# A change to a kernel

A Trainium2 kernel in raw Bass. Each change is traced through the code before it is run; then its result is given, and at the end why.

## The inputs

From the reference program:

~~~python
kernel_name = 'mk_decoder_postln_d2_seqx_r8_ce7ea5'
~~~

The reference program's inputs, by name, type and shape:

~~~text
x: float32 [4, 256, 256]
ctx_512: float32 [4, 256, 64]
L0_attn_Wqkv: float32 [768, 256]
L0_attn_bqkv: float32 [768]
L0_attn_Wout: float32 [256, 256]
L0_attn_bout: float32 [256]
L0_xattn_W_k: float32 [64, 64]
L0_xattn_b_k: float32 [64]
L0_xattn_ln_gamma: float32 [256]
L0_xattn_ln_beta: float32 [256]
L0_ffn_W_g: float32 [1024, 256]
L0_ffn_W_u: float32 [1024, 256]
L0_ffn_W_d: float32 [256, 1024]
L1_attn_wq: float32 [256, 2048]
L1_attn_bq: float32 [2048]
L1_attn_wkv: float32 [256, 1024]
L1_attn_bkv: float32 [1024]
L1_attn_wo: float32 [2048, 256]
L1_xattn_Wq: float32 [256, 256]
L1_xattn_Wkv_expand: float32 [512, 64]
L1_xattn_Wout: float32 [256, 256]
L1_ffn_gate_w: float32 [16, 256]
L1_ffn_expert_bias: float32 [16]
L1_ffn_w_gate: float32 [16, 128, 256]
L1_ffn_w_up: float32 [16, 128, 256]
L1_ffn_w_down: float32 [16, 256, 128]
L1_ffn_sw_gate: float32 [128, 256]
L1_ffn_sw_up: float32 [128, 256]
L1_ffn_sw_down: float32 [256, 128]
~~~

## The kernel

This version passes the check below. Parts that the changes do not touch are left out, as marked.

~~~python
from contextlib import ExitStack
import numpy as np
import concourse.bass as bass
from concourse import mybir
F32 = mybir.dt.float32
F32R = mybir.dt.float32r
BF16 = mybir.dt.bfloat16
U32 = mybir.dt.uint32
ACT = mybir.ActivationFunctionType
ALU = mybir.AluOpType
AX = mybir.AxisListType
P = 128
B, S, D = 4, 256, 256
TILES = B * S // P
C = D // P
NH, HD = 16, 16
G, QPG, DW = 4, 4, 128
L = 64
FF = 1024
E, I, TOPK = 16, 128, 4
# ... lines 21 to 35 left out
class BankUses:
    def __init__(self):
        self.count = [START, START, START]
        self.turn = 0
        self.of = {}
    def take(self, key):
        n = self.turn
        self.of[key] = (n, self.count[n])
        self.count[n] += 1
        self.turn = (n + 1) % 3
        return self.of[key]
def build(nc, t, stop=6):
    ctx = ExitStack()
    with ctx:
# ... lines 50 to 53 left out
        X = sb("X", [P, TILES, D])
        XT = sb("XT", [P, C, B * S])
# ... lines 56 to 68 left out
        bout = sb("bout", [P, D])
# ... lines 70 to 108 left out
        finv = sb("finv", [P, 2])
        sg = sb("sg", [P, 2, 512])
        pr = sb("pr", [P, 2, 512])
        prT = sb("prT", [P, 2, 2, 512], F32R)
# ... lines 113 to 118 left out
        gw = sb("gw", [P, C, E])
        eb = sb("eb", [P, E])
# ... lines 121 to 124 left out
        iota = sb("iota", [P, E])
        csum = sb("csum", [P, TILES])
        cinv = sb("cinv", [P, TILES])
        cw = sb("cw", [P, TILES, E + 1])
# ... lines 129 to 142 left out
        sc_ = sb("sc_", [P, TILES, E])
        sel = sb("sel", [P, TILES, E])
        eq = sb("eq", [P, TILES, TOPK, E])
        pick = sb("pick", [P, TILES, E])
        cws = sb("cws", [P, TILES, E])
# ... lines 148 to 168 left out
        gread = [sem(f"general{n}_read") for n in range(3)]
# ... lines 170 to 182 left out
        ln_step = [sem(f"ln{q}_step") for q in range(6)]
# ... lines 184 to 204 left out
        e_silu = Steps(sem("e_silu"))
        e_h = Steps(sem("e_hidden"))
        e_hi = Steps(sem("e_hidden_high"))
        e_lo = Steps(sem("e_hidden_low"))
        e_cw = sem("e_cw")
        gu_parts = sem("gate_up_parts")
        down_parts = sem("down_parts")
        stored = sem("stored")
        uses = BankUses()
        LOOP_USES = {3: (0, 16, G - 2, 0), 5: (2, 4, E + 1, 0)}
        base = {}
        def loop_uses(sub):
            first, per, count, after = LOOP_USES[sub]
            base[sub] = list(uses.count)
            for n in range(2):
                uses.count[n] += (first + per * count + after) // 2
        def gk(sub, i, n):
            first, per, _, _ = LOOP_USES[sub]
            before = per // 2 if sub == 3 else 0
            return i * (per // 2) + (base[sub][n % 2] + (first + n) // 2 - before)
        def down_k(v, n=1):
            return v + (base[5][n] + 1)
        def g_take(pe, k, n):
            pe.wait_ge(gread[n], k)
            return pG[n]
        def g_wait(eng, k, n):
            eng.wait_ge(gfull[n], k + 1)
            return pG[n]
        def g_result(eng, k, n):
            eng.wait_ge(gread[n], k + 1)
        def full(eng, *key):
            n, k = uses.of[key]
            return g_wait(eng, k, n), n
        def result(eng, *key):
            n, k = uses.of[key]
            g_result(eng, k, n)
        KINDS = (("first", 0), ("second", 0), ("second", 2))
        narrow_units = [(4 * hg + o, kind) for hg in range(4) for kind, o in KINDS]
        wide_units = [(o, kind) for b in range(B) for kind, o in KINDS]
        UNITS_AT = {0: 0, 3: B * UN, 4: B * UN + G * UW}
        OUTS_AT = {0: 0, 3: B * 2, 4: B * 2 + G * 8}
        def by_head(ap, kind):
            return ap.rearrange("p (h k) -> p h k", h=4 if kind == "first" else 2)
        FIRST_STEP = -13
        WIDE_AT = 66
        WIDE_FROM = 83
        WIDE_READY = 89
        STEPS_END = {0: WIDE_FROM + 34 if stop > 3 else WIDE_READY, 4: (B - 1) * UN + 23}
        FRONT_STEPS = 24
        LAST_AT = {0: 50, 4: 20}
        BATCHES_AT = {0: 0, 4: B}
        def tasks(sub, s):
            return [(b, s - UN * b) for b in range(B)]
        def unit(sub, s):
# ... lines 259 to 268 left out
        SECOND_AT = {"first": WIDE_READY - WIDE_FROM, "middle": 0, "last": 0}
        DELAY = {"first": SECOND_AT["first"] - 1, "middle": 0, "last": 0}
# ... lines 271 to 276 left out
        def wide_projection(phase, k):
            k -= SECOND_AT[phase]
            own = [m for m in range(QPG + 2) if k == max(m - 1, 0)]
            return [("second", m) for m in own] + [("first", m) for m in range(QPG + 2) if k == 11 + m and phase != "last"]
# ... lines 281 to 291 left out
        def wide_use(phase, g, what, m):
            if phase != "middle":
                return uses.of["wide", phase, what, m]
# ... lines 295 to 302 left out
        def after_last_group(eng, sems, phase, g, what, m):
            if phase != "first":
# ... lines 305 to 309 left out
        def _(pe):
# ... lines 311 to 314 left out
            def take(*key):
                n, k = uses.take(key)
                return g_take(pe, k, n), n
            def score_unit(sub, u0, u, b, h0, kind):
# ... lines 319 to 321 left out
                if kind == "first":
# ... lines 323 to 343 left out
            def value_unit(sub, u0, o, o0, u, first, b, h0, kind):
                if first:
# ... lines 346 to 348 left out
                for q in range(4):
                    h, kt = (h0 + q, 0) if kind == "first" else (h0 + q // 2, q % 2)
                    src = probT[:, u % N_PT, q * P:(q + 1) * P]
                    if sub == 3:
                        a = pe.matmul(bank[:, h * P:(h + 1) * P], vw[:, 2 * b + kt, :], src, start=kt == 0,
                                      stop=kind == "first" or kt == 1, skip_group_check=True)
                    else:
                        r, q0 = (h % 8) // 2, 0 if kind == "first" else P
                        a = pe.matmul(bank[32 * r:32 * r + 32, q0:q0 + P], vn[:, b % 2, kt, h, :], src,
                                      start=kind == "first" and h % 2 == 0,
                                      stop=h % 2 == 1 and (kind == "first" or kt == 1), skip_group_check=True)
# ... lines 360 to 366 left out
            def project(sub, b, what):
                if what == "k":
                    result(pe, "xT", sub, b)
# ... lines 370 to 374 left out
                for m in range(2):
# ... lines 376 to 380 left out
                    for c in range(C):
                        a = pe.matmul(bank[:, m * S:(m + 1) * S], w[:, c, w0:w0 + P], XT[:, c, b * S:(b + 1) * S],
                                      start=c == 0, stop=c == 1)
                a.then_inc(gfull[n], 1)
            def project_values(sub, b):
# ... lines 386 to 388 left out
                for q in range(2):
# ... lines 390 to 392 left out
                    else:
                        for c in range(C):
                            a = pe.matmul(bank[:, q * D:(q + 1) * D], XT[:, c, tok:tok + P], wqkv[:, c, 2 * D:3 * D],
# ... lines 396 to 407 left out
            def gated_softmax(b, o):
                bs = slice(b * S, (b + 1) * S)
                if o == 18:
                    if b == 0:
                        pe.wait_ge(ld["ctx"], 16)
                    bank, n = take("kvT", b)
                    pe.matmul(bank[0:L, 0:S], wk[:, :], cx[:, bs], start=True, stop=True).then_inc(gfull[n], 1)
                    bank, n = take("kv", b)
                    for q in range(2):
                        a = pe.matmul(bank[:, q * L:(q + 1) * L], cx[:, b * S + q * P:b * S + (q + 1) * P], wk[:, :],
                                      start=True, stop=True)
                    a.then_inc(gfull[n], 1)
                if o == 20:
                    pe.wait_ge(x_done[0], b + 1)
                    transpose_batch(X[:, 2 * b:2 * b + 2, :], "x1T", b)
                if o == 22:
                    result(pe, "x1T", b)
                    result(pe, "kv", b)
                    bank, n = take("ctx", b)
                    for c in range(C):
                        a = pe.matmul(bank[0:L, 0:S], kv[:, c, :], XT[:, c, bs], start=c == 0, stop=c == 1)
                    a.then_inc(gfull[n], 1)
                if o == 24:
                    result(pe, "ctx", b)
                    result(pe, "kvT", b)
                    bank, n = take("sim", b)
                    for q in range(2):
                        a = pe.matmul(bank[:, q * D:(q + 1) * D], oT[:, q * P:(q + 1) * P], kvT[:, :], start=True, stop=True)
                    a.then_inc(gfull[n], 1)
            def feed_forward(b, o):
                if o == 34:
                    pe.wait_ge(f_step, 11 * b + 11)
                    transpose_batch(xn, "qT", b)
                for at, which in ((36, "gate"), (37, "up")):
                    k = f_unit(o, at)
                    if k is not None:
                        if k == 0:
                            result(pe, "qT", b)
                        if b == 0 and k == 0:
                            pe.wait_ge(signs, 4)
                        bank, n = take(which, b, k)
                        for c in range(C):
                            a = pe.matmul(bank[:, :], qT[:, c, (k // 2) * P:(k // 2 + 1) * P],
                                          sgu[:, 0 if which == "gate" else 1, c, (k % 2) * 512:(k % 2 + 1) * 512],
                                          start=c == 0, stop=c == 1)
                        a.then_inc(gfull[n], 1)
                k = f_unit(o, 39)
                if k is not None:
                    result(pe, "up", b, k)
                    bank, n = take("prT", b, k)
                    for w in range(4):
                        a = pe.transpose(bank[:, w * P:(w + 1) * P], pr[:, k % 2, w * P:(w + 1) * P], ident[:, :])
                    a.then_inc(gfull[n], 1)
                if o in (43, 47):
                    q = (o - 43) // 4
                    pe.wait_ge(signs, 6)
                    for k in (2 * q, 2 * q + 1):
                        result(pe, "prT", b, k)
                    bank, n = take("down", b, q)
                    for w in range(8):
                        for part in range(2):
                            a = pe.matmul(bank[:, 0:D], prT[:, w // 4, part, (w % 4) * P:(w % 4 + 1) * P], wd[:, w, :],
                                          start=w + part == 0, stop=w == 7 and part == 1)
                    a.then_inc(gfull[n], 1)
# ... lines 472 to 482 left out
            def background(sub, s):
                for b, o in tasks(sub, s):
                    if o == -11:
# ... lines 486 to 489 left out
                        transpose_batch(X[:, 2 * b:2 * b + 2, :], "xT", sub, b)
# ... lines 491 to 498 left out
                    if sub == 0 and stop > 1:
                        gated_softmax(b, o)
                    if sub == 0 and stop > 2:
                        feed_forward(b, o)
                    if o == LAST_AT[sub] and stop > (3 if sub == 0 else 5):
                        pe.wait_ge(x_done[2 if sub == 0 else 4], b + 1)
                        transpose_batch(X[:, 2 * b:2 * b + 2, :], "last", sub, b)
# ... lines 506 to 509 left out
                if sub == 0 and stop > 3 and WIDE_AT <= s < WIDE_AT + QPG + 2:
                    n = s - WIDE_AT
                    if n == 0:
                        for b in range(2):
                            result(pe, "last", 0, b)
# ... lines 515 to 519 left out
            def stream(sub, start):
                for s in range(start, STEPS_END[sub]):
                    at = unit(sub, s)
                    if at is not None:
                        b, k, _ = at
                        if k == 0:
                            pe.wait_ge(qk_low, 2 * (BATCHES_AT[sub] + b) + 2)
                            result(pe, "v", sub, b)
# ... lines 528 to 535 left out
                    if at is not None:
                        b, k, _ = at
                        value_unit(sub, UNITS_AT[sub], 2 * b + k // 6, OUTS_AT[sub], s - 4, k % 6 == 0, b, *narrow_units[k])
                    if sub == 0 and stop > 3 and s >= WIDE_FROM:
                        wide_step("first", 0, s - WIDE_FROM)
                    background(sub, s)
            def wide_step(phase, g, k):
                u0, o0 = g * UW + UNITS_AT[3], g * 8 + OUTS_AT[3]
                if k == 0:
                    for m in range(QPG + 2):
                        if phase == "first":
                            result(pe, "wide", m)
                        elif m >= QPG:
                            after_last_group(pe, gread, phase, g, "first", m)
# ... lines 550 to 563 left out
                def take_wide(what, m):
                    if phase != "middle":
                        return take("wide", phase, what, m)
                    n, count = wide_use(phase, g, what, m)
# ... lines 568 to 620 left out
            if stop > 5:
                pe.wait_ge(ld["e"], 32)
                loop_uses(5)
                for b in range(B):
                    result(pe, "last", 4, b)
                for n in (0, 1):
                    bank = g_take(pe, base[5][n], n)
                    for q in range(4):
                        for c in range(C):
                            tile = 4 * n + q
                            a = pe.matmul(bank[:, q * E:(q + 1) * E], XT[:, c, tile * P:(tile + 1) * P], gw[:, c, :],
                                          start=c == 0, stop=c == 1)
                    a.then_inc(gfull[n % 2], 1)
                def down(v, q):
# ... lines 635 to 645 left out
                with pe.Fori(0, E // 2) as i:
                    for q in range(4):
# ... lines 648 to 652 left out
                        down(i * 4 + q, q)
                pe.wait_ge(down_parts, 2 * E + 2)
                for q in range(2):
                    down(2 * E + q, q)
        @block.sync
        def _(sp):
# ... lines 659 to 686 left out
            load(X[:, 0:2, :], x[:, 0:2, :], "x0")
# ... lines 688 to 693 left out
            load(X[:, 2:TILES, :], x[:, 2:TILES, :], "x")
            load(cx[:, :], t["ctxT"], "ctx")
            spread_keys(0, 0)
            load(bout[:, :], t["bout"].partition_broadcast(P), "a0")
# ... lines 698 to 719 left out
            if stop > 3:
                with sp.Fori(1, G) as g:
# ... lines 722 to 737 left out
            if stop > 5:
                with sp.Fori(1, E // 2) as i:
# ... lines 740 to 744 left out
                sp.wait_ge(gu_parts, 2 * E - 2)
                sp.wait_ge(down_parts, 2 * E - 2)
                load(we[:, 0, :], t["wexp"][E, :, :], "exp0")
            out = t["out"].rearrange("(t p) d -> p t d", p=P)
            for tiles, batches in ((slice(0, 4), 2), (slice(4, 6), 3), (slice(6, 8), 4)):
                sp.wait_ge(x_done[stop - 1], batches)
                sp.dma_start(out[:, tiles, :], X[:, tiles, :]).then_inc(stored, 16)
            sp.wait_ge(stored, 48)
        @block.gpsimd
        def _(pool):
# ... lines 755 to 762 left out
            pool.iota(iota[:, :], pattern=[[1, E]], base=0, channel_multiplier=0,
# ... lines 764 to 768 left out
            def norm(u0, u, kind):
# ... lines 770 to 772 left out
                pool.tensor_tensor(v, v, rinv[:, u % N_P, 0:n].unsqueeze(2).broadcast_to(list(v.shape)),
                                   ALU.mult).then_inc(normed.sem, 1)
            def ln_root(sub, b):
                pool.wait_ge(ln_step[sub], (b + 1) * LN_STEPS[sub])
                pool.tensor_tensor(rstd[:, b, :], veps[:, b, :], mhalf[:, 0:2], ALU.pow).then_inc(ln_rstd[sub], 1)
            def low_piece(piece, n, high_done, low_done):
                x, dst = piece
                pool.wait_ge(high_done, n + 1)
                pool.tensor_tensor(dst[:, 1], x, dst[:, 0], ALU.subtract).then_inc(low_done, 1)
            def parts(x, dst, k, sem_):
# ... lines 783 to 785 left out
                pool.tensor_tensor(low, x, high, ALU.subtract).then_inc(sem_, 1)
            def low_activations(sub, b, xt):
                bs = slice(b * S, (b + 1) * S)
                low_piece((XT[:, :, bs], xt[:, :, :, bs]), b, xt_hi[sub], xt_lo[sub])
# ... lines 790 to 793 left out
            def low_part(low, x, high, which, sub, b):
                result(pool, which, sub, b)
                pool.tensor_tensor(low, x[:, :, :], high, ALU.subtract).then_inc(qk_low, 1)
            def background(sub, s):
                for b, o in tasks(sub, s):
                    if sub == 4 and o == -13:
                        ln_root(3, b)
                    if sub == 4 and b == 0 and o == -4:
                        for batch in range(B):
                            wide_full(pool, "last", G - 1, "out", batch)
# ... lines 804 to 836 left out
            def stream(sub, start):
                for s in range(start, STEPS_END[sub]):
# ... lines 839 to 842 left out
                    if sub == 0 and stop > 3 and s >= WIDE_FROM:
                        wide_step("first", 0, s - WIDE_FROM)
            def wide_step(phase, g, k):
# ... lines 846 to 851 left out
                if 0 <= k < 5 and phase != "last":
                    low_piece(W_PIECES[k], g * 5 + (5 + k), w_hi, w_lo)
                if k == 0 and phase == "last":
                    pool.wait_ge(w_used, G)
                    pool.memset(kbd[:, 1, :, :, :].bitcast(F32), 0.0).then_inc(low_zeroed, 1)
            stream(0, FIRST_STEP)
            if stop > 3:
                with pool.Fori(1, G - 1) as g:
                    for k in range(WIDE_STEPS["middle"]):
                        wide_step("middle", g, k)
                for k in range(WIDE_STEPS["last"]):
                    wide_step("last", G - 1, k)
                    if k >= FRONT_STEPS + FIRST_STEP and stop > 4:
                        background(4, k - FRONT_STEPS)
# ... lines 866 to 868 left out
            if stop > 4:
                stream(4, WIDE_STEPS["last"] - FRONT_STEPS)
            if stop > 5:
# ... lines 872 to 878 left out
                with pool.Fori(1, E // 2) as i:
# ... lines 880 to 883 left out
                split_gu(E, 0)
                split_down(E, 0)
# ... lines 886 to 888 left out
        def _(act):
# ... lines 890 to 903 left out
            def evacuate_out(sub, s):
# ... lines 905 to 913 left out
                act.activation(an[:, b % 2, k // 6, :], pO[k // 6][:, 0:S], ACT.Copy).then_inc(oread.sem, 1)
            def queries_or_keys(sub, b, which):
                n = BATCHES_AT[sub] + b
                if sub == 4 and b < 2:
                    act.wait_ge(w_used, G)
# ... lines 919 to 929 left out
                scale = HD ** -0.5 if which == "q" else 1.0
                for dst in (qf, qr[:, b % 2, 0]) if which == "q" else (kf, kr[:, 0]):
                    if sub == 0:
                        for m in range(2):
                            bias = bqs[:, m:m + 1] if which == "q" else bqk[:, 2 + m:3 + m]
                            a = act.activation(dst[:, m, :], bank[:, m * S:(m + 1) * S], ACT.Identity, bias=bias, scale=scale)
                    else:
                        a = act.activation(dst[:, :, :], bank[:, :].rearrange("p (m s) -> p m s", m=2), ACT.Copy, scale=scale)
                a.then_inc(gread[g], 1)
            def copy_xT(b, *key):
                bank, n = full(act, *key)
                act.activation(XT[:, :, b * S:(b + 1) * S], bank[:, :].rearrange("p (c s) -> p c s", c=C), ACT.Copy).then_inc(gread[n], 1)
            def gated_softmax(b, o):
                if o == 19:
                    if b == 0:
                        act.wait_ge(ld["a0"], 64)
                    if b > 0:
                        full(act, "sim", b - 1)
                    bank, n = full(act, "kvT", b)
                    act.activation(kvT[:, :], bank[0:L, 0:S], ACT.Identity, bias=bk[:, 0:1]).then_inc(gread[n], 1)
                if o == 23:
                    bank, n = full(act, "ctx", b)
                    act.activation(oT[:, :], bank[0:L, 0:S], ACT.Copy, scale=D ** -0.5).then_inc(gread[n], 1)
                if o == 25:
                    if b > 0:
                        act.wait_ge(x1_step, 9 * b)
                    bank, n = full(act, "sim", b)
                    act.activation(z[:, :, :], bank[:, :].rearrange("p (t d) -> p t d", t=2), ACT.Copy).then_inc(gread[n], 1)
                if o == 28:
                    act.wait_ge(x1_step, 9 * b + 7)
                    for q in range(2):
                        e = act.activation(z[:, q, :], z[:, q, :], ACT.Exp, bias=xnm[:, q:q + 1],
                                           accum_out=xsm[:, q:q + 1])
                    e.then_inc(x1_exp, 1)
            def feed_forward(b, o):
                k = f_unit(o, 37)
                if k is not None:
                    v = 4 * b + k
                    if v >= 2:
                        result(act, "up", (v - 2) // 4, (v - 2) % 4)
                    bank, n = full(act, "gate", b, k)
                    act.activation(sg[:, k % 2, :], bank[:, :], ACT.Silu, scale=finv[:, k // 2:k // 2 + 1]).then_inc(gread[n], 1)
                k = f_unit(o, 40)
                if k is not None:
                    if k >= 2 or b > 0:
                        full(act, "down", *((b, 0) if k >= 2 else (b - 1, 1)))
                    bank, n = full(act, "prT", b, k)
                    act.activation(prT[:, k % 2, 0, :], bank[:, :], ACT.Copy).then_inc(f_hi, 1)
            def sign_weights(s):
                if s == 0:
                    act.wait_ge(ld["f"], 64)
# ... lines 981 to 985 left out
            def silu_half(v, q):
                act.wait_ge(e_gu.sem, e_gu.done(v))
                act.wait_ge(e_h.sem, e_h.free(v, 2))
                act.activation(sg[:, q % 2, :], pS[q % 2][:, :], ACT.Silu).then_inc(e_silu.sem, 1)
            def hidden_high(v, q):
                act.wait_ge(e_h.sem, e_h.done(v))
                act.wait_ge(gfull[1], down_k(v - 4) + 1)
# ... lines 993 to 1000 stand in the diff
                        queries_or_keys(sub, b, "q")
                    if sub == 0 and stop > 1:
# ... lines 1003 to 1008 stand in the diff
                                act.wait_ge(k_spread[hg], 4 * 16 * B)
                        result(act, "last", sub, b)
                        bs = slice(b * S, (b + 1) * S)
                        act.activation((xt_wide if sub == 0 else XTr)[:, 0, :, bs], XT[:, :, bs],
                                       ACT.Copy).then_inc(xt_hi[sub], 1)
                if sub == 4 and stop > 5 and s == 55:
# ... lines 1015 to 1026 left out
            def stream(sub, start):
                for s in range(start, STEPS_END[sub]):
# ... lines 1029 to 1033 left out
                    if sub == 0 and stop > 3 and s >= WIDE_FROM:
                        wide_step("first", 0, s - WIDE_FROM)
            def bias_tables(g):
# ... lines 1037 to 1039 left out
                act.activation(bws[:, :], bw[:, :], ACT.Copy, scale=DW ** -0.5).then_inc(w_bias, 1)
# ... lines 1041 to 1045 left out
            def high_piece(piece, done):
                x, dst = piece
                act.activation(dst[:, 0], x, ACT.Copy).then_inc(done, 1)
            def wide_step(phase, g, k):
# ... lines 1050 to 1057 left out
                if 0 <= p < 5 and phase != "last":
# ... lines 1059 to 1068 left out
                if u is not None and u % 3 != 1:
# ... lines 1070 to 1075 left out
                    act.activation(aw[:, b % 2, :, half * P:half * P + P],
                                   pO[half][:, :].rearrange("p (h q) -> p h q", h=QPG),
                                   ACT.Copy).then_inc(aw_hi.sem, 1)
            act.wait_ge(ld["bqk"], 16)
            act.activation(bqs[:, :], bqk[:, 0:2], ACT.Copy, scale=HD ** -0.5).then_inc(bias_q, 1)
            act.wait_ge(bias_q, 1)
            stream(0, FIRST_STEP)
            if stop > 3:
                for b in (B - 2, B - 1):
                    wide_full(act, "first", 0, "out", b)
                with act.Fori(1, G - 1) as g:
                    for k in range(WIDE_STEPS["middle"]):
                        wide_step("middle", g, k)
                for k in range(WIDE_STEPS["last"]):
                    if k >= FRONT_STEPS + FIRST_STEP and stop > 4:
                        background(4, k - FRONT_STEPS)
                    wide_step("last", G - 1, k)
            if stop > 4:
                stream(4, WIDE_STEPS["last"] - FRONT_STEPS)
            if stop > 5:
                for n in (0, 1):
                    bank = g_wait(act, base[5][n], n)
                    act.activation(sc_[:, 4 * n:4 * (n + 1), :], bank[:, 0:4 * E].rearrange("p (t e) -> p t e", e=E),
                                   ACT.Sigmoid).then_inc(gread[n % 2], 1)
                silu_half(1, 1)
                with act.Fori(0, E // 2) as i:
# ... lines 1102 to 1104 left out
                hidden_high(2 * E + 1, 1)
        @block.vector
        def _(dve):
            for st in (maxed, recip, copied, e_h, e_lo):
                dve.sem_inc(st.sem, AHEAD)
            for st in gread:
                dve.sem_inc(st, START)
            dve.memset(vn[:, :, :, :, :], 0.0).then_inc(vn_zeroed, 1)
            def max_unit(u0, u, kind):
                dve.wait_ge(score.sem, score.done(u0 + u))
                v = by_head(pS[u % 2][:, :], kind)
                dve.reduce_max(nmax[:, u % N_P, 0:v.shape[1]], v, AX.X, negate=True).then_inc(maxed.sem, 1)
            def recip_unit(u0, u, kind):
                dve.wait_ge(exped.sem, exped.done(u0 + u))
                dve.wait_ge(normed.sem, normed.free(u0 + u, N_P))
                n = 4 if kind == "first" else 2
# ... lines 1121 to 1125 left out
            def ln_stats(sub, b):
                at = b * LN_STEPS[sub] + LN_STEPS[sub] - 3
                if sub > 0:
                    dve.wait_ge(x_done[sub - 1], b + 1)
                if at > 0:
                    dve.wait_ge(ln_step[sub], at)
                for q in range(2):
                    a = dve.bn_stats(stat[:, b, q, :], X[:, 2 * b + q, :])
                a.then_inc(ln_step[sub], 1)
                dve.wait_ge(ln_step[sub], at + 1)
                for q in range(2):
                    a = dve.bn_aggr(mv[:, b, q, :], stat[:, b, q, :])
                a.then_inc(ln_step[sub], 1)
                dve.wait_ge(ln_step[sub], at + 2)
                dve.tensor_scalar(veps[:, b, :], mv[:, b, :, 1], EPS_LN, None, ALU.add).then_inc(ln_step[sub], 1)
            def ln_apply(sub, b):
                dve.wait_ge(ln_rstd[sub], b + 1)
                for q in range(2):
                    a = dve.tensor_scalar(X[:, 2 * b + q, :], X[:, 2 * b + q, :], mv[:, b, q, 0:1], rstd[:, b, q:q + 1],
                                          ALU.subtract, ALU.mult)
                a.then_inc(x_done[sub], 1)
            def add_out(sub, b):
                if sub == 0 and b == 0:
                    dve.wait_ge(ld["a0"], 64)
                    dve.wait_ge(ld["x1"], 48)
# ... lines 1151 to 1156 stand in the diff
                ln_stats(sub, b)
            def copy_xT(b, *key):
                bank, n = full(dve, *key)
                dve.tensor_copy(XT[:, :, b * S:(b + 1) * S], bank[:, :].rearrange("p (c s) -> p c s", c=C)).then_inc(gread[n], 1)
            def values(sub, b):
                if b >= 2:
                    dve.wait_ge(pved.sem, pved.done(UNITS_AT[sub] + (b - 1) * UN - 1))
                elif sub == 4:
                    dve.wait_ge(pved.sem, pved.done(B * UN - 1))
                dve.wait_ge(vn_zeroed, 1)
                if sub == 0 and b == 0:
                    dve.wait_ge(ld["bv"], 16)
                bank, n = full(dve, "v", sub, b)
                src = bank[:, :].rearrange("p (t s e d) -> p t s e d", t=2, e=2, d=HD)
                for q in range(2):
                    for e in range(2):
                        dst = vn[:, b % 2, q, e::2, e * HD:(e + 1) * HD]
                        if sub == 0:
                            bias = bv[:, :].rearrange("p (s e d) -> p s e d", e=2, d=HD)[:, :, e, :]
                            a = dve.tensor_tensor(dst, src[:, q, :, e, :], bias, ALU.add)
                        else:
                            a = dve.tensor_copy(dst, src[:, q, :, e, :])
                a.then_inc(gread[n], 1)
            def gated_softmax(b, o):
                at = 9 * b
                if o == 19:
# ... lines 1183 to 1185 left out
                    dve.tensor_tensor(kv[:, :, :], bank[:, 0:2 * L].rearrange("p (t d) -> p t d", d=L),
                                      bkb[:, :].unsqueeze(1).broadcast_to([P, 2, L]), ALU.add).then_inc(gread[n], 1)
                if o == 21:
                    copy_xT(b, "x1T", b)
                if o == 26:
                    result(dve, "sim", b)
# ... lines 1192 to 1201 left out
                    dve.tensor_scalar(xve[:, :], xmv[:, :, 1], EPS_X, None, ALU.add).then_inc(x1_step, 1)
                if o == 27:
                    dve.wait_ge(x1_rstd, b + 1)
                    for q in range(2):
                        a = dve.tensor_scalar(z[:, q, :], z[:, q, :], xmv[:, q, 0:1], xrs[:, q:q + 1],
                                              ALU.subtract, ALU.mult)
                    a.then_inc(x1_step, 1)
                    dve.wait_ge(x1_step, at + 4)
                    dve.tensor_tensor(z[:, :, :], z[:, :, :], gam[:, :].unsqueeze(1).broadcast_to([P, 2, D]),
                                      ALU.mult).then_inc(x1_step, 1)
                    dve.wait_ge(x1_step, at + 5)
                    dve.tensor_tensor(z[:, :, :], z[:, :, :], bet[:, :].unsqueeze(1).broadcast_to([P, 2, D]),
                                      ALU.add).then_inc(x1_step, 1)
                    dve.wait_ge(x1_step, at + 6)
                    dve.reduce_max(xnm[:, :], z[:, :, :], AX.X, negate=True).then_inc(x1_step, 1)
                if o == 29:
# ... lines 1218 to 1220 left out
                    for q in range(2):
                        a = dve.scalar_tensor_tensor(X[:, 2 * b + q, :], z[:, q, :], xri[:, q:q + 1],
                                                     X[:, 2 * b + q, :], ALU.mult, ALU.add)
                    a.then_inc(x1_step, 1)
                    dve.wait_ge(x1_step, at + 9)
                    ln_stats(1, b)
                if o == 30:
                    ln_apply(1, b)
            def feed_forward(b, o):
                at = 11 * b
                if o == 31:
# ... lines 1232 to 1234 left out
                    for q in range(2):
                        a = dve.bn_stats(fst[:, q, :], X[:, 2 * b + q, :])
# ... lines 1237 to 1242 left out
                    dve.tensor_scalar(fve[:, :], fmv[:, :, 1], EPS_F, None, ALU.add).then_inc(f_step, 1)
                if o == 32:
                    dve.wait_ge(f_rstd, b + 1)
                    for q in range(2):
                        a = dve.tensor_scalar(xn[:, q, :], X[:, 2 * b + q, :], fmv[:, q, 0:1], frs[:, q:q + 1],
                                              ALU.subtract, ALU.mult)
                    a.then_inc(f_step, 1)
                    dve.wait_ge(f_step, at + 4)
                    dve.reduce_max(amax[:, :], xn[:, :, :], AX.X, apply_absolute_value=True).then_inc(f_step, 1)
                    dve.wait_ge(f_step, at + 5)
                    dve.reciprocal(fsc[:, :], amax[:, :]).then_inc(f_step, 1)
                    if b > 0:
                        result(dve, "up", b - 1, 3)
                    dve.tensor_scalar(finv[:, :], amax[:, :], 1.0 / 127.0, None, ALU.mult).then_inc(f_step, 1)
                    dve.wait_ge(f_step, at + 7)
                    dve.tensor_scalar(fsc[:, :], fsc[:, :], 127.0, None, ALU.mult).then_inc(f_step, 1)
                if o == 33:
                    dve.wait_ge(f_step, at + 8)
                    for q in range(2):
                        a = dve.tensor_scalar(xn[:, q, :], xn[:, q, :], fsc[:, q:q + 1], ROUND, ALU.mult, ALU.add)
                    a.then_inc(f_step, 1)
                    dve.wait_ge(f_step, at + 9)
                    dve.tensor_scalar(xn[:, :, :], xn[:, :, :], ROUND, 127.0, ALU.subtract, ALU.min).then_inc(f_step, 1)
                    dve.wait_ge(f_step, at + 10)
                    dve.tensor_scalar(xn[:, :, :], xn[:, :, :], -128.0, None, ALU.max).then_inc(f_step, 1)
                if o == 35:
                    bank, n = full(dve, "qT", b)
                    dve.tensor_copy(qT[:, :, :], bank[:, :].rearrange("p (c s) -> p c s", c=C)).then_inc(gread[n], 1)
                k = f_unit(o, 38)
                if k is not None:
                    v = 4 * b + k
                    result(dve, "gate", b, k)
                    if v >= 2:
                        full(dve, "prT", (v - 2) // 4, (v - 2) % 4)
                    bank, n = full(dve, "up", b, k)
                    dve.scalar_tensor_tensor(pr[:, k % 2, :], bank[:, :], finv[:, k // 2:k // 2 + 1],
                                             sg[:, k % 2, :], ALU.mult, ALU.mult).then_inc(gread[n], 1)
                k = f_unit(o, 41)
                if k is not None:
                    bank, n = full(dve, "prT", b, k)
                    dve.wait_ge(f_hi, 4 * b + k + 1)
                    dve.tensor_tensor(prT[:, k % 2, 1, :], bank[:, :], prT[:, k % 2, 0, :], ALU.subtract).then_inc(gread[n], 1)
                if o in (44, 48):
# ... lines 1286 to 1295 stand in the diff
                dve.wait_ge(e_silu.sem, e_silu.done(v))
                dve.wait_ge(e_hi.sem, e_hi.free(v, 2))
                dve.wait_ge(e_lo.sem, e_lo.free(v, 2))
                dve.tensor_tensor(pr[:, q % 2, :], (pT, pG[2])[q % 2][:, :], sg[:, q % 2, :], ALU.mult).then_inc(e_h.sem, 1)
            def hidden_low(v, q):
# ... lines 1301 to 1306 stand in the diff
                        wide_read(dve, "last", G - 1, "out", b)
# ... lines 1308 to 1325 stand in the diff
                    hidden_low(0, 0)
                if sub == 0 and stop > 3 and WIDE_AT < s <= WIDE_AT + QPG + 2:
                    n = s - 1 - WIDE_AT
                    if n == 0:
                        dve.wait_ge(w_bias, START + 2)
# ... lines 1331 to 1336 stand in the diff
                    at = unit(sub, s)
                    if at is not None:
                        max_unit(UNITS_AT[sub], s, narrow_units[at[1]][1])
                    at = unit(sub, s - 1)
                    if at is not None:
# ... lines 1342 to 1347 stand in the diff
                u0, o0 = g * UW + UNITS_AT[3], g * 8 + OUTS_AT[3]
                if k == 0 and phase == "last":
                    for n in range(2):
                        dve.wait_ge(gread[n], gk(3, g, n))
                def results(wanted):
                    for what, m in wide_projection(phase, k - 1):
                        if what != wanted:
                            continue
                        if (what, m) == ("second", 0) and phase != "first":
                            dve.wait_ge(score.sem, score.done(u0 - 1))
                            dve.wait_ge(pved.sem, pved.done(u0 - 1))
                        if (what, m) == ("first", 0):
# ... lines 1360 to 1363 left out
                        wide_result(bank, 1 if what == "second" else 0, m).then_inc(gread[n], 1)
# ... lines 1365 to 1370 left out
                if u is not None and u % 3 != 1:
# ... lines 1372 to 1374 left out
                    dve.tensor_tensor(aw_low[:, b % 2, :, cols], pO[half][:, :].rearrange("p (h q) -> p h q", h=QPG),
                                      aw[:, b % 2, :, cols], ALU.subtract).then_inc(oread.sem, 1)
# ... lines 1377 to 1385 left out
                results("first")
                b = wide_out(phase, k - 1)
                if b is not None:
                    bank, n = wide_full(dve, phase, g, "out", b)
                    if phase == "middle":
                        dve.wait_ge(gread[n], wide_use(phase, g, "out", b)[1])
                    xb = X[:, 2 * b:2 * b + 2, :]
                    dve.tensor_tensor(xb, bank[:, :].rearrange("p (t d) -> p t d", t=2), xb, ALU.add).then_inc(gread[n], 1)
            def wide_result(bank, half, n):
                b512 = bank[:, :].rearrange("p (b s) -> p b s", b=2)
                cols = slice(half * 512, (half + 1) * 512)
                if n < QPG:
                    return dve.scalar_tensor_tensor(qw[:, n, cols].rearrange("p (b s) -> p b s", b=2), b512, DW ** -0.5,
                                                    peb[:, n, :].unsqueeze(1).broadcast_to([P, 2, S]), ALU.mult, ALU.add)
                if n == QPG:
                    return dve.tensor_tensor(kw[:, cols].rearrange("p (b s) -> p b s", b=2), b512,
                                             peb[:, QPG, :].unsqueeze(1).broadcast_to([P, 2, S]), ALU.add)
                return dve.tensor_tensor(vw[:, 4 * half:4 * half + 4, :], bank[:, :].rearrange("p (t d) -> p t d", t=4),
                                         bvw[:, :].unsqueeze(1).broadcast_to([P, 4, DW]), ALU.add)
            stream(0, FIRST_STEP)
            if stop > 3:
                for b in range(B):
                    wide_read(dve, "first", 0, "out", b)
                with dve.Fori(1, G - 1) as g:
                    for k in range(WIDE_STEPS["middle"]):
                        wide_step("middle", g, k)
# ... lines 1412 to 1417 stand in the diff
                    wide_read(dve, "last", G - 1, "out", b)
                    ln_stats(3, b)
                    ln_apply(3, b)
            if stop > 4:
                stream(4, WIDE_STEPS["last"] - FRONT_STEPS)
            if stop > 5:
                dve.wait_ge(ld["e"], 32)
                for n in (0, 1):
                    g_result(dve, base[5][n], n)
                wide = [P, TILES, E]
                dve.tensor_tensor(sel[:, :, :], sc_[:, :, :], eb[:, :].unsqueeze(1).broadcast_to(wide), ALU.add).then_inc(e_step, 1)
# ... lines 1429 to 1440 left out
                for q in range(TOPK):
                    a = dve.tensor_tensor(eq[:, :, q, :], iota[:, :].unsqueeze(1).broadcast_to(wide),
                                          topf[:, :, q:q + 1].broadcast_to(wide), ALU.is_equal)
                a.then_inc(e_step, 1)
                dve.wait_ge(e_step, 5)
                dve.tensor_reduce(pick[:, :, :], eq[:, :, :, :].rearrange("p t k e -> p t e k"), AX.X, ALU.add).then_inc(e_step, 1)
# ... lines 1447 to 1449 left out
                dve.tensor_reduce(csum[:, :], cws[:, :, :], AX.X, ALU.add).then_inc(e_step, 1)
# ... lines 1451 to 1453 left out
                dve.tensor_tensor(cw[:, :, 0:E], cws[:, :, :], cinv[:, :].unsqueeze(2).broadcast_to(wide), ALU.mult).then_inc(e_step, 1)
                dve.memset(cw[:, :, E:E + 1], 1.0).then_inc(e_step, 1)
                dve.wait_ge(e_step, 11)
                def combine(v, q):
                    for n in range(2):
                        bank = g_wait(dve, down_k(v, n), n)
                        dve.wait_ge(gread[n], down_k(v, n))
                        for w in range(2):
                            tile = 4 * (q % 2) + 2 * n + w
                            a = dve.scalar_tensor_tensor(X[:, tile, :], bank[:, w * D:(w + 1) * D],
                                                         cwe[:, (q // 2) % 2, tile:tile + 1], X[:, tile, :],
                                                         ALU.mult, ALU.add)
                        a.then_inc(gread[n], 1)
# ... lines 1467 to 1469 left out
                with dve.Fori(0, E // 2) as i:
                    dve.wait_ge(gread[1], down_k(i * 4))
# ... lines 1472 to 1479 left out
                hidden_low(2 * E + 1, 1)
                dve.wait_ge(gread[1], down_k(2 * E))
                expert_weights(slice(E, E + 1), 0).then_inc(e_cw, 1)
                dve.wait_ge(e_cw, E // 2 + 1)
                for q in range(2):
                    combine(2 * E + q, q)
                    for n in range(2):
                        g_result(dve, down_k(2 * E + q, n), n)
                    for b in (2 * q, 2 * q + 1):
                        ln_stats(5, b)
                    for b in (2 * q, 2 * q + 1):
                        ln_apply(5, b)
# ... lines 1492 to 1499 left out
def layouts(a):
    wq = a["L1_attn_wq"].reshape(C, P, G, 512).transpose(2, 1, 0, 3).reshape(G, P, 1024)
    wkv = a["L1_attn_wkv"].reshape(C, P, G, 256).transpose(2, 1, 0, 3).reshape(G, P, 512)
    wo = a["L1_attn_wo"].reshape(G, QPG, P, D).transpose(0, 2, 1, 3).reshape(G, P, 1024)
    bkv = a["L1_attn_bkv"].reshape(G, 2, P)
    bq = a["L1_attn_bq"].reshape(G, QPG, P).transpose(0, 2, 1)
# ... lines 1506 to 1510 left out
    out = {
# ... lines 1512 to 1517 left out
        "bout": a["L0_attn_bout"],
# ... lines 1519 to 1526 left out
        "bwide": np.concatenate([bq, bkv[:, 0, :, None], np.zeros((G, P, 3), np.float32)], axis=2),
# ... lines 1528 to 1548 left out
~~~

## The check

Each version is built for the chip and then run in the instruction-level simulator with its race detector on. The run must end, and the outputs must be finite and agree with the reference within bounds. A version can fail by a data race, a semaphore race, a deadlock, NaN or inf, wrong values, a read of memory that it has not written, or a refusal by the build. The simulator fills memory that was never written with NaN and refuses most reads of bytes that still belong to an earlier tile.

## Change 1, to the kernel above

~~~diff
--- before.py
+++ after.py
@@ -993,8 +993,6 @@
                 act.activation(hid[:, q % 4, 0, :], pr[:, q % 2, :], ACT.Copy).then_inc(e_hi.sem, 1)
             def background(sub, s):
                 for b, o in tasks(sub, s):
-                    if o == -10:
-                        copy_xT(b, "xT", sub, b)
                     if o == -9:
                         queries_or_keys(sub, b, "k")
                     if o == -8:
@@ -1003,6 +1001,8 @@
                         gated_softmax(b, o)
                     if sub == 0 and stop > 2:
                         feed_forward(b, o)
+                    if o == LAST_AT[sub] + 1 and stop > (3 if sub == 0 else 5):
+                        copy_xT(b, "last", sub, b)
                     if o == LAST_AT[sub] + 2 and stop > (3 if sub == 0 else 5):
                         if sub == 0 and b == 0:
                             for hg in range(4):
@@ -1151,6 +1151,8 @@
                 bank, n = full(dve, "out", sub, b)
                 xb = X[:, 2 * b:2 * b + 2, :]
                 dve.tensor_tensor(xb, bank[:, :].rearrange("p (t d) -> p t d", t=2), xb, ALU.add).then_inc(gread[n], 1)
+            def out_stats(sub, b):
+                xb = X[:, 2 * b:2 * b + 2, :]
                 result(dve, "out", sub, b)
                 if sub == 0:
                     dve.tensor_tensor(xb, xb, bout[:, :].unsqueeze(1).broadcast_to([P, 2, D]), ALU.add).then_inc(ln_step[0], 1)
@@ -1286,10 +1288,10 @@
                     q = (o - 44) // 4
                     bank, n = full(dve, "down", b, q)
                     dve.tensor_tensor(X[:, 2 * b + q, :], bank[:, 0:D], X[:, 2 * b + q, :], ALU.add).then_inc(gread[n], 1)
-                    if q == 1:
-                        for w in range(2):
-                            result(dve, "down", b, w)
-                        ln_stats(2, b)
+                if o == 50:
+                    for w in range(2):
+                        result(dve, "down", b, w)
+                    ln_stats(2, b)
                 if o == 49:
                     ln_apply(2, b)
             def hidden(v, q):
@@ -1301,6 +1303,7 @@
                 dve.wait_ge(e_h.sem, e_h.done(v))
                 dve.wait_ge(e_hi.sem, e_hi.done(v))
                 dve.tensor_tensor(hid[:, q % 4, 1, :], pr[:, q % 2, :], hid[:, q % 4, 0, :], ALU.subtract).then_inc(e_lo.sem, 1)
+            LATE = (27, 29, 30, 31, 32, 33, 49)
             def background(sub, s):
                 for b, o in tasks(sub, s):
                     if sub == 4 and o == -13:
@@ -1308,18 +1311,16 @@
                         ln_stats(3, b)
                     if sub == 4 and o == -12:
                         ln_apply(3, b)
+                    if o == -10:
+                        copy_xT(b, "xT", sub, b)
                     if o == -7:
                         values(sub, b)
                     if o == 18:
                         add_out(sub, b)
-                    if o == 19:
-                        ln_apply(sub, b)
-                    if sub == 0 and stop > 1:
+                    if sub == 0 and stop > 1 and o in (19, 21):
                         gated_softmax(b, o)
-                    if sub == 0 and stop > 2:
+                    if sub == 0 and stop > 2 and o not in LATE:
                         feed_forward(b, o)
-                    if o == LAST_AT[sub] + 1 and stop > (3 if sub == 0 else 5):
-                        copy_xT(b, "last", sub, b)
                 if sub == 4 and stop > 5 and s == 56:
                     hidden(0, 0)
                 if sub == 4 and stop > 5 and s == 58:
@@ -1331,6 +1332,18 @@
                         dve.wait_ge(signs, 6)
                     bank, g = full(dve, "wide", n)
                     wide_result(bank, 0, n).then_inc(gread[g], 1)
+            def late_background(sub, s):
+                for b, o in tasks(sub, s):
+                    if o == 18:
+                        out_stats(sub, b)
+                    if o == 19:
+                        ln_apply(sub, b)
+                    if sub == 0 and stop > 1 and o not in (19, 21):
+                        gated_softmax(b, o)
+                    if sub == 0 and stop > 2 and o in LATE:
+                        feed_forward(b, o)
+                    if sub == 0 and stop > 2 and o == 48:
+                        feed_forward(b, 50)
             def stream(sub, start):
                 for s in range(start, STEPS_END[sub]):
                     background(sub, s)
@@ -1342,6 +1355,7 @@
                         recip_unit(UNITS_AT[sub], s - 1, narrow_units[at[1]][1])
                     if unit(sub, s - 3) is not None:
                         copy_unit(UNITS_AT[sub], s - 3)
+                    late_background(sub, s)
                     if sub == 0 and stop > 3 and s >= WIDE_FROM:
                         wide_step("first", 0, s - WIDE_FROM)
             def wide_step(phase, g, k):
@@ -1412,6 +1426,7 @@
                 for k in range(WIDE_STEPS["last"]):
                     if k >= FRONT_STEPS + FIRST_STEP and stop > 4:
                         background(4, k - FRONT_STEPS)
+                        late_background(4, k - FRONT_STEPS)
                     wide_step("last", G - 1, k)
             if stop == 4:
                 for b in range(B):
~~~

### Trace

1. The diff, hunk by hunk.
- ACT `background`: the `copy_xT(b, "xT", sub, b)` at o == -10 goes away, and a `copy_xT(b, "last", sub, b)` at `LAST_AT[sub] + 1` arrives. Touches XT[:, :, bs], a general bank, and gread[n].
- DVE `add_out` is split. The addition from PSUM stays; waiting for its result, adding `bout` and `ln_stats(sub, b)` become `out_stats`. Touches X, ln_step[sub].
- DVE `feed_forward`: the waits on "down" and `ln_stats(2, b)` leave the `q == 1` branch and stand under `if o == 50:`. Touches stat, mv, veps, ln_step[2].
- New tuple `LATE = (27, 29, 30, 31, 32, 33, 49)`.
- DVE `background`: gains the "xT" copy at -10, loses `ln_apply` at 19 and the "last" copy, and filters `gated_softmax` by `o in (19, 21)` and `feed_forward` by `o not in LATE`.
- New `late_background`: `out_stats` at 18, `ln_apply` at 19, the other parts of `gated_softmax`, the LATE parts of `feed_forward`, and `feed_forward(b, 50)` at o == 48.
- `stream` and the "last" loop call `late_background`.

2. ACT and DVE exchange XT copies. Can the two engines' increments of gread[n] mix? PE takes a bank through `pe.wait_ge(gread[n], k)`, so use k+1 of bank n does not begin until the evacuation of use k has incremented. The evacuator waits on `gfull[n] >= k + 1`. The increments are therefore a chain whichever engine makes them.

3. Is XT still ordered for the "last" copy on ACT? The previous writer is the DVE "x1T" copy. PE waits `result(pe, "x1T", b)` before the ctx matmuls, which read XT[:, c, bs], and later transposes "last". `full(act, "last", 0, b)` follows those matmuls, since the Trainium skill's page on TensorE says that matmuls complete in program order. ACT then reads XT after `result(act, "last", sub, b)`, a wait on its own increment. That read is covered.

4. Is XT ordered for the "xT" copy on DVE in sub 4? Sub 0's last readers include ACT's `xt_wide` copy and Pool's `low_piece`. DVE has since evacuated the wide projections with `full(dve, "wide", n)`, whose matmuls consume those parts; the PE waits for xt_lo are in omitted lines. Nothing printed contradicts the order. In sub 0, each batch's XT slice is first written by this copy, and PE's projection waits `result(pe, "xT", sub, b)`.

5. `out_stats` at 18: X is written by the addition in `background`, which increments gread[n]; `result(dve, "out", sub, b)` comes before the `bout` addition and so covers the read-after-write. Then `ln_stats` uses `at` = b * LN_STEPS + LN_STEPS - 3 and waits `ln_step[sub] >= at` if positive. For sub 0, the extra `bout` increment makes four steps per batch. The name `xb` is defined anew in the function. This hunk holds.

6. The schedule of `feed_forward`. The step distance between batches is UN, 12 by `narrow_units`, so o = s - 12b. For batch 0 at s = 48: `background` calls `feed_forward(0, 48)`, because 48 is not in LATE. The branch `o in (44, 48)` adds tile 1. After the units, `late_background` calls the LATE parts (48 is not one), then `feed_forward(b, 50)`. There `if o == 50:` waits for both "down" results and runs `ln_stats(2, 0)`: ln_step[2] goes 0, 1, 2, 3 if LN_STEPS[2] is 3. The form of `at`, with one extra step only in sub 0, fits that; the table itself is left out. At s = 49, 49 is in LATE, so `late_background` runs `ln_apply(2, 0)`: it waits on ln_rstd[2] >= 1, writes X[:, 0, :] and X[:, 1, :], and increments x_done[2].

7. The value 50 is used as a pretended offset. Does a real o ever equal 50? `tasks` returns `[(b, s - UN * b) for b in range(B)]` without a filter. `stream(0, FIRST_STEP)` runs s from -13 to STEPS_END[0] - 1 = 83 + 34 - 1 = 116. Batch 0 reaches o = 50 at s = 50, batch 1 at 62, batch 2 at 74, batch 3 at 86. The guard in `background` is `sub == 0 and stop > 2 and o not in LATE`, and 50 is not in LATE. So `feed_forward(0, 50)` runs a second time at s = 50, from `background`, and executes `ln_stats(2, 0)` again.

8. What does the second run meet? Its waits, in order: `result(dve, "down", 0, w)`, met since step 48; `x_done[1] >= 1`, met long before; no `at` wait, because at = 0. Then `dve.bn_stats(stat[:, 0, q, :], X[:, q, :])` reads X. Its writer, `ln_apply(2, 0)`, was issued at the end of step 49, and task b = 0 comes first in step 50. No wide step lies between, since s < WIDE_FROM = 83. The increment that publishes the write is x_done[2], and nothing on DVE waits for it before the read. The Trainium skill's Vector engine page says that the DRAIN does not make a same-engine read-after-write safe and that a semaphore is needed. This is an unordered pair of accesses to X.

9. The pair inside the second run: `bn_stats` increments ln_step[2] from 3 to 4, and the next wait is `ln_step[2] >= at + 1`, that is 1, already met. `bn_aggr` reads the stat bytes with no effective wait. The `veps` addition likewise waits for 2 and passes at once, so it reads mv without order. These are two more unordered pairs.

10. Batch 1: after the duplicate, ln_step[2] is 6. Pool's `ln_root(2, 1)` waits `(b + 1) * LN_STEPS[2]` = 6, which is met before batch 1's statistics at s = 60. Pool can read veps[:, 1, :] before DVE writes it. On such a schedule, bytes never written could also be read, but that is later in time than step 8.

11. The other moved parts: with `LATE` holding 27, 29 and 30, `feed_forward` does nothing there, and 31 to 33 are real late parts. `gated_softmax` parts 26, 27, 29 and 30 run late and carry their own x1_step waits. The late call in the "last" loop is for sub 4, where only 18 and 19 do work. No cycle of waits shows, because the moved parts release x_done and step semaphores, while the general-bank evacuations stay early.

12. Weighing: the duplicate `ln_stats(2, b)` at the real o = 50 is certain, since neither LATE nor `tasks` excludes it. First met is the read of X behind `ln_apply(2, 0)` with no wait on x_done[2], then the stat and mv reads behind stale counts, then Pool's early read of veps. Later consequences would be wrong or NaN values, but the race detector should speak first. The forecast is a data race.

Verdict before the run: it fails with a data race (chance of passing: 4 in 100).

### Result

The version failed with a data race.

~~~text
RaceCondition: Single-core race (core 0)
READ(X) without proper synchronization with prior op WRITE(X) which is DVE instruction #285, but this READ is only synchronized with DVE instructions through #283.
Prior Instruction I-6722 : DVE TensorScalarPtr wait:S[ln2_rstd]>=1 out=[dt.float32@X_set:[[2048, 128], [1, 256]]] in=[dt.float32@X_set:[[2048, 128], [1, 256]], dt.float32@mv_set:[[16, 128], [1, 1]], dt.float32@rstd_set:[[8, 128], [1, 1]]] op0=AluOpType.subtract reverse0=False op1=AluOpType.mult reverse1=False apply_transpose=False is_tensor_scalar_addr=False is_scalar_tensor_tensor=False is_tensor_tensor_scan=False negate_second_output=False 
Current Instruction I-6727 : DVE BNStats wait:S[x1_done]>=1 out=[dt.float32@stat_set:[[48, 128], [1, 6]]] in=[dt.float32@X_set:[[2048, 128], [1, 256]]] 
~~~

## Trying a fix

Steps 7 and 8 found this: I-6727 is the `bn_stats` of the second `feed_forward(0, 50)`, run at the real o = 50, and I-6722 (#285) belongs to `ln_apply(2, 0)`. The statistics need a name of their own, which no offset can call; both late places stay.

~~~diff
--- before.py
+++ after.py
@@ -1289,10 +1289,10 @@
                     bank, n = full(dve, "down", b, q)
                     dve.tensor_tensor(X[:, 2 * b + q, :], bank[:, 0:D], X[:, 2 * b + q, :], ALU.add).then_inc(gread[n], 1)
-                if o == 50:
-                    for w in range(2):
-                        result(dve, "down", b, w)
-                    ln_stats(2, b)
                 if o == 49:
                     ln_apply(2, b)
+            def down_stats(b):
+                for w in range(2):
+                    result(dve, "down", b, w)
+                ln_stats(2, b)
             def hidden(v, q):
                 dve.wait_ge(e_silu.sem, e_silu.done(v))
@@ -1344,5 +1344,5 @@
                         feed_forward(b, o)
                     if sub == 0 and stop > 2 and o == 48:
-                        feed_forward(b, 50)
+                        down_stats(b)
             def stream(sub, start):
                 for s in range(start, STEPS_END[sub]):
~~~

`down_stats(b)` runs once per batch, at the late part of o = 48, so `ln_step[2]` again counts one set of statistics per batch, ahead of `ln_apply(2, b)` at 49. Both "down" results are still awaited. No semaphore or buffer is added. The remaining risk is a second fault in the exchanged XT copies, chiefly the sub 4 "xT" copy on DVE, whose order after Pool's reads likely rests on left-out waits; it looks the smaller possibility. Chance of passing: 78 in 100.

The patched version passed the check.

The run confirms that the X race is gone with one `down_stats(b)` per batch; the patched version was not run on a chip. The patch cures the fault and gives up no part of the change. The forecast's remark on the sub 4 "xT" copy guessed at left-out waits; that copy passed here but was not tested alone. Another place to mend is the filter in `background`, with `o != 50` added; that form was not run.

## Why change 1 failed

The deciding rule is the message's, backed by the Trainium skill's Vector engine page: program order does not make a same-engine read-after-write safe. Before the change, `ln_stats(2, b)` stood under `q == 1`, ran once per batch, and came before the apply.

On the reported pair one DVE op likely intervenes, which the page measured as enough, so that read alone may come out right. Pool's early read of `veps` can harm a chip run (not run).

The trace in hindsight. The forecast was right, and steps 7 and 8 decided it.

One remark in step 10 is false: an early read of `veps[:, 1, :]` would not meet bytes never written, since `ln_stats(0, 1)` at s = 30 and `ln_stats(1, 1)` at s = 41 have written them; it would meet stale values. A remark in step 11 is false too: part 30 is `ln_apply(1, b)`, which waits on `ln_rstd[1]` and has no `x1_step` wait. The distance of 12 in step 6 was inferred from `narrow_units`, and LN_STEPS[2] = 3 was assumed; both definitions are left out. Step 4 rested partly on omitted PE waits, and the `full(dve, "wide", n)` it names goes with `wide_result(bank, 0, n)`, which fills half 0, batches 0 and 1, so it does not speak for batches 2 and 3.

The failing run settles only the X pair. It stopped before it could report the stat and mv pairs of step 9 or Pool's early read of step 10. The patched version has none of these three, since it runs `ln_stats(2, b)` once per batch.

To carry over. When a change calls a step-dispatched function with a made-up step number, check whether the ordinary loop also reaches that number and passes the filter, and count the semaphore increments that a second run adds.
